# A change to a kernel

A Trainium2 kernel in raw Bass. Each change is traced through the code before it is run; then its result is given, and at the end why.

## The inputs

From the reference program:

~~~python
kernel_name = 'mk_gnn_resnorm_d4_gnn_r32_f0b73e'
~~~

The reference program's inputs, by name, type and shape:

~~~text
x: float32 [3125, 128]
src: int32 [100000]
dst: int32 [100000]
edge_attr_32: float32 [100000, 32]
edge_type_9: int32 [100000]
edge_weight: float32 [100000]
L0_gnn_W1: float32 [128, 128]
L0_gnn_b1: float32 [128]
L0_gnn_W2: float32 [128, 128]
L0_gnn_b2: float32 [128]
L1_gnn_Wq: float32 [128, 128]
L1_gnn_bq: float32 [128]
L1_gnn_Wk: float32 [128, 128]
L1_gnn_bk: float32 [128]
L1_gnn_Wv: float32 [128, 128]
L1_gnn_bv: float32 [128]
L1_gnn_We: float32 [32, 128]
L1_gnn_Wskip: float32 [128, 128]
L1_gnn_bskip: float32 [128]
L1_gnn_W1: float32 [128, 128]
L1_gnn_b1: float32 [128]
L1_gnn_W2: float32 [128, 128]
L1_gnn_b2: float32 [128]
L3_gnn_weights: float32 [3, 18, 128, 128]
L3_gnn_biases: float32 [3, 18, 128]
~~~

## The kernel

This version passes the check below. Parts that the changes do not touch are left out, as marked.

~~~python
from contextlib import ExitStack
import numpy as np
import concourse.bass as bass
from concourse import mybir
ALU = mybir.AluOpType
ACT = mybir.ActivationFunctionType
F32 = mybir.dt.float32
I32 = mybir.dt.int32
U16 = mybir.dt.uint16
BF16 = mybir.dt.bfloat16
AX = mybir.AxisListType
P = 128
D = 128
N = 3125
E = 100000
BLOCKS = -(-N // P)
ROWS = BLOCKS * P
# ... lines 18 to 20 left out
CHUNK = 5
CHUNKS = BLOCKS // CHUNK
CW = CHUNK * D
# ... lines 24 to 31 left out
HEADS = 4
HEAD = D // HEADS
EDGE_DIM = 32
AW = D + HEADS
# ... lines 36 to 44 left out
REGIONS = 4
# ... lines 46 to 58 left out
EPS = 1e-5
BANK = 512
assert 2 * GROUP * (RING - 4) >= BLOCKS - 1 + GROUP and PAIRS_PAD % 24 == 0 and PAIRS_PAD + 2 * GROUP <= PAIR_COLS and BLOCKS % CHUNK == 0 and TILES % (2 * SCAT) == 0
assert ROWS % NODES == 0 and KEYS <= P and SPLITS % REGIONS == 0 and REGIONS * REGION <= 8 * BANK and CHUNK_W * (REGIONS - 1) >= GROUP
class Memory:
    spent = []
    def __init__(self, nc, stack):
        self.nc, self.stack = nc, stack
    @classmethod
    def clear(cls, nc):
        nc.clear_and_free_semaphores(cls.spent)
        nc.all_engine_barrier()
        cls.spent = []
    def sb(self, name, shape, dt=F32):
        return self.stack.enter_context(self.nc.sbuf_tensor(name, shape, dt))
    def sem(self, name):
        s = self.nc.alloc_semaphore(name)
        Memory.spent.append(s)
        return s
class Chain:
    def __init__(self, eng, sem, start=0):
        self.eng, self.sem, self.start, self.n = eng, sem, start, 0
# ... lines 81 to 96 left out
        consts, packed, counted, summed, flagged = (m.sem(n) for n in (
            "consts", "packed", "counted", "fall_sum", "flagged"))
        order, moved = m.sem("rec_order"), S["attr_moved"]
        blank, raw_in, in_place, turned, kept = m.sem("w_blank"), m.sem("raw_in"), S["w_in_place"], m.sem("w_turned"), m.sem("w_kept")
# ... lines 101 to 106 left out
        block = stack.enter_context(nc.Block())
# ... lines 108 to 192 left out
            link(dve.tensor_copy(flag_f[:, :], S["ps"][0:1, 0:1]))
# ... lines 194 to 196 left out
            dve.tensor_copy(S["w_l0"][:, :], S["ps"][:, BANK:BANK + 2 * D]).then_inc(kept, 1)
            dve.wait_ge(kept, 1)
        @block.tensor
        def _(pe):
            pe.wait_ge(counted, 1)
            pe.wait_ge(placed, 4)
            pe.matmul(S["ps"][:, 0:1], S["ones"][:, :], nfall[:, :], start=True, stop=True).then_inc(summed, 1)
            pe.wait_ge(raw_in, 32)
            for k in range(2):
                last = pe.transpose(S["ps"][:, BANK + k * D:BANK + (k + 1) * D], raw_w12[:, k, :], S["ident"][:, :])
            last.then_inc(turned, 1)
# ... lines 208 to 215 left out
        at = m.sb(name + "_at", [P, TILES])
# ... lines 217 to 219 left out
        first = m.sb(name + "_first", [P, 1])
        ranked, prefixed, order, again = (m.sem(name + n) for n in ("_ranked", "_prefixed", "_order", "_again"))
        rv = S["rec"][:, :].rearrange("p (c r) -> p c r", r=REC)
        STEPS = 5
        block = stack.enter_context(nc.Block())
# ... lines 225 to 241 left out
                step(dve.tensor_tensor(first[:, :], S["ps"][:, 0:1], total[:, :], ALU.add))
                step(dve.tensor_tensor(total[:, :], S["ps"][:, 1:2], total[:, :], ALU.add))
# ... lines 244 to 251 left out
        def _(pe):
            with pe.Fori(0, keys) as i:
                pe.wait_ge(ranked, i + 1)
                last = rank[:, TILES - 1:TILES]
                pe.matmul(S["ps"][:, 0:1], S["strict"][:, :], last, start=True, stop=True)
                pe.matmul(S["ps"][:, 1:2], S["ones"][:, :], last, start=True, stop=True).then_inc(prefixed, 1)
def scatter_records(nc, S, name, target, attr_from=None, attr_to=None):
# ... lines 259 to 263 left out
        copied = [m.sem(f"{name}_copied{h}") for h in range(2)]
# ... lines 265 to 268 left out
        block = stack.enter_context(nc.Block())
# ... lines 270 to 300 left out
            def _(act):
                act.wait_ge(S["attr_moved"], 32)
                act.dma_start(attr_from.rearrange("(a n) d -> a (n d)", a=P), attr_to.rearrange("(a n) d -> a (n d)", a=P)).then_inc(aside, 16)
            @block.sync
            def _(sp):
                sp.wait_ge(aside, 16)
                whole = attr_from.rearrange("(p c) d -> p c d", p=P)
                def one_round(i, again):
                    for h in range(2):
                        if again:
                            sp.wait_ge(sent[h], i * per)
                        sp.dma_start(feats[:, h * SCAT * EDGE_DIM:(h + 1) * SCAT * EDGE_DIM].rearrange("p (c d) -> p c d", d=EDGE_DIM),
                                     whole[:, bass.ds(i * (2 * SCAT) + h * SCAT, SCAT), :]).then_inc(fetched[h], 16)
                one_round(0, False)
                with sp.Fori(1, SCAT_ROUNDS) as i:
                    one_round(i, True)
# ... lines 317 to 319 left out
        block = stack.enter_context(nc.Block())
        @block.sync
        def _(sp):
            sp.dma_start(S["rec"][:, :], dram["rec_by_dst"].rearrange("(p c) r -> p (c r)", p=P)).then_inc(moved, 16)
            sp.wait_ge(moved, 16)
RECORD_PARTS = {"index": 6, "link": 302, "l0": 70, "m0": 30, "project": 22, "maxima": 82, "weigh": 100, "m1": 42, "l2": 76, "norm": 0}
# ... lines 326 to 328 left out
    first = sum(RECORD_PARTS[n] for n in names[:names.index(stage)])
    return first, first + RECORD_PARTS[stage]
class Stair:
    def __init__(self, m, S, name, per, pair_blocks, outputs, stored=False):
# ... lines 333 to 352 left out
        self.split = m.sb(name + "_split", [P, SPLIT_BLOCKS]) if self.windows else None
        self.columns = m.sb(name + "_columns", [P, self.steps_of])
        self.turned_columns = m.sb(name + "_rowsteps", [self.steps_of, P], I32)
def index_stage(nc, S, dram, tag, node_field, records, specs, send=None):
    with ExitStack() as stack:
# ... lines 358 to 362 left out
        ready, spread, tiled, stepped, flipped, listed = (m.sem(tag + n) for n in (
            "_iota", "_spread", "_tiled", "_stepped", "_flipped", "_listed"))
        got = [m.sem(f"{tag}_got{k}") for k in range(len(stairs))]
        order, built, turned, kept, filed, saved = (m.sem(tag + n) for n in (
# ... lines 367 to 369 left out
        block = stack.enter_context(nc.Block())
# ... lines 371 to 418 left out
                        link(dve.tensor_scalar(below[:, :], S["ps"][:, 0:TILES], s.held[:, c:c + 1], 0.0, ALU.is_lt, ALU.add,
                                               accum_out=s.count[:, blocks + c:blocks + c + 1]))
                link(dve.tensor_tensor(s.climb[:, :], s.climb[:, :], S["ps"][:, 0:TILES], ALU.add))
# ... lines 422 to 457 left out
                dve.tensor_copy(s.turned_columns[:, :], S["ps"][0:s.steps_of, (3 + 4 * k) * BANK:(3 + 4 * k) * BANK + P]).then_inc(listed, 1)
# ... lines 459 to 508 left out
        def _(act):
            for n, (s, array, what) in enumerate(outputs):
                act.wait_ge(turned, n + 1)
                act.activation(array[:, :], turn_of(n, s.cols), ACT.Copy).then_inc(kept, 1)
            act.wait_ge(kept, len(outputs))
def sort_by_block(nc, S, dram):
# ... lines 515 to 517 left out
    with ExitStack() as stack:
# ... lines 519 to 528 left out
        through = m.sb("sb_through", [ROWS3, TILES])
        first = m.sb("sb_first", [ROWS3, 1])
        before = m.sb("sb_before", [ROWS3, 1])
# ... lines 532 to 534 left out
        order, ready, marked, added, asked, told, split, spread, ranked, chose = (m.sem("sb_" + n) for n in (
# ... lines 536 to 538 left out
        ps = S["ps"]
        block = stack.enter_context(nc.Block())
# ... lines 541 to 557 left out
                dve.tensor_scalar_mul(digit_of[lo:lo + 32, :], S["ident"][lo:lo + 32, lo:lo + BLOCKS], value).then_inc(ready, 1)
# ... lines 559 to 597 left out
        def _(act):
            act.wait_ge(ready, 8)
            act.activation(chosen[:, :, :], digit_of[:, :].unsqueeze(2).to_broadcast([ROWS3, BLOCKS, P]), ACT.Copy).then_inc(spread, 1)
# ... lines 601 to 625 left out
def send_records(pool, S, dram, stage):
    first, last = part_of(stage)
    send_some(pool, S, dram, first, last)
    if last == TILES:
        pool.wait_ge(S["sent"], 16 * TILES)
def link_nodes(nc, S, dram):
    WHOLE, REST = divmod(W_GROUPS, W_WAYS)
    MAIN = KEYS // 16 * 16
    with ExitStack() as stack:
# ... lines 635 to 643 left out
        evicted, saved = ([m.sem(f"ln_{n}{r}") for r in range(REGIONS)] for n in ("evicted", "saved"))
        ps, steps = S["ps"], S["win_steps"]
        block = stack.enter_context(nc.Block())
        @block.gpsimd
        def _(pool):
            tiles = dram["attr"].rearrange("(t e) d -> t (e d)", e=P)
            first, last = part_of("link")
# ... lines 651 to 720 left out
        def _(sp):
            with sp.Fori(0, SPLITS // REGIONS) as i:
                for r in range(REGIONS):
                    sp.wait_ge(evicted[r], i + 1)
                    for lo, hi in ((0, MAIN), (MAIN, KEYS)):
                        for k in range(2):
                            sp.dma_start(dram["linked"][k, bass.ds(i * (REGIONS * CHUNK_W) + r * CHUNK_W, CHUNK_W), lo:hi, :].rearrange("w k s -> k w s"),
                                         out[lo:hi, r, :].rearrange("k (w a s) -> k w a s", a=2, s=P)[:, :, k, :]).then_inc(saved[r], 16)
            for r in range(REGIONS):
                sp.wait_ge(saved[r], 64 * (SPLITS // REGIONS + 1))
def linked_sum(nc, S, dram, tag, which, weights=None, biases=None):
    WAYS = 4
    with ExitStack() as stack:
# ... lines 734 to 737 left out
        cleared, summed, copied, counted = (m.sem(f"{tag}_{n}") for n in ("cleared", "summed", "copied", "counted"))
        ps, half = S["ps"], ROWS // 2
        table = dram["linked"][which].rearrange("w (n h) s -> (w n) (h s)", n=NODES)
        block = stack.enter_context(nc.Block())
# ... lines 742 to 749 left out
        def _(sp):
            fetch(sp, 0, half)
            if weights is not None:
                last = weights.shape[0] - 1
                sp.dma_start(S["ms_w"][:, :].rearrange("p (r h) -> p r h", h=D), weights[last].rearrange("r e h -> e r h")).then_inc(S["ms_loaded"], 16)
                sp.dma_start(S["ms_b"][:, :], biases[last].rearrange("(a r) h -> a (r h)", a=1).to_broadcast([P, RW])).then_inc(S["ms_loaded"], 16)
        @block.scalar
        def _(act):
            fetch(act, half, ROWS)
# ... lines 759 to 776 left out
        def _(dve):
            dve.memset(ps[:, :], 0.0).then_inc(cleared, 1)
            if which == 0:
# ... lines 780 to 785 left out
                sums = S["sums"][:, :].rearrange("p (b w) -> p b w", w=AW)
# ... lines 787 to 791 left out
        def _(pool):
            send_records(pool, S, dram, tag)
# ... lines 794 to 796 left out
    _, values = nc.values_load_multi_w_load_instructions(
        S[name + "_steps"][0:1, bass.ds(start + base, GROUP)], engines=[eng], min_val=0, max_val=limits[table],
        skip_runtime_bounds_check_because="counts of blocks and tiles, capped when they were made")
    return values
def gather_sum(nc, S, dram, tag, name, table, index, fresh=True, back=False):
# ... lines 802 to 805 left out
    with ExitStack() as stack:
# ... lines 807 to 810 left out
        summed, heated = ([m.sem(f"{tag}_{n}{q}") for q in range(WAYS)] for n in ("summed", "hot"))
        cleared, numbered = m.sem(tag + "_cleared"), m.sem(tag + "_numbered")
        loc, ps = S[name + "_loc"], S["ps"]
        iota = ps[:, 7 * BANK:7 * BANK + P]
        area = ps[:, 7 * BANK + P:7 * BANK + P + PIECE]
        if back:
            y = m.sb(tag + "_y", [P, 2, HW])
            product, biased = m.sem(tag + "_product"), m.sem(tag + "_biased")
            saved = [m.sem(f"{tag}_saved{k}") for k in range(2)]
# ... lines 820 to 825 left out
            fetched, stored, carried, ready, climbing, tiled, got_rows, stepped, flipped, listed, order, packed, built, flat, placed, filed = (
# ... lines 827 to 834 left out
        block = stack.enter_context(nc.Block())
# ... lines 836 to 867 left out
        def _(act):
            if back:
                keep_rows(act, 1, 0, ROWS_BEFORE)
                for n, (array, k, lo, hi) in enumerate(flats):
                    act.wait_ge(flat, n + 1)
                    act.activation(array[:, lo:hi], free[:, 0:hi - lo], ACT.Copy).then_inc(placed, 1)
                keep_rows(act, 1, ROWS_BEFORE, BLOCKS)
                act.wait_ge(placed, len(flats))
# ... lines 876 to 898 left out
        def _(dve):
# ... lines 900 to 906 left out
            def bias(b):
# ... lines 908 to 963 left out
            else:
                with dve.Fori(0, WHOLE) as i:
                    for k in range(RING):
                        dve.wait_ge(summed[k % WAYS], i * (RING // WAYS) + (k // WAYS + 1))
                        compare(k % WAYS, start_of(i, k))
                for k in range(REST):
                    dve.wait_ge(summed[k % WAYS], (WHOLE * RING + k) // WAYS + 1)
                    compare(k % WAYS, start_of(WHOLE, k))
        @block.tensor
        def _(pe):
            for q in range(WAYS):
                pe.sem_inc(summed[q], 1)
            if fresh:
                pe.wait_ge(cleared, 1)
            def landed_group(i, k, lands, pairs=GROUP):
# ... lines 979 to 987 left out
                last.then_inc(summed[q], 1)
            def lands_in(n):
                return max(0, min(GROUP, TILES - n * GROUP))
            def rows_of(b, n):
                pe.wait_ge(heated[n % WAYS], n // WAYS + 1)
                for k in range(PIECES):
                    if b or k:
                        pe.wait_ge(biased, b * PIECES + k)
                    pe.matmul(area, S["x_t"][:, b * D:(b + 1) * D], S["ms_w"][:, HW + k * PIECE:HW + (k + 1) * PIECE],
                              start=True, stop=True).then_inc(product, 1)
            def flatten(n):
                array, k, lo, hi = flats[n]
                pe.wait_ge(built, k + 1)
                for at in range(lo, hi, P):
                    tall = min(P, hi - at)
                    last = pe.transpose(free[:, at - lo:at - lo + tall], wide[0:tall, k, at:at + P], S["ident"][0:tall, 0:tall])
                last.then_inc(flat, 1)
                pe.wait_ge(placed, n + 1)
            if back:
                for n in range(GROUPS):
# ... lines 1008 to 1011 left out
                    if n == FLIP_AT:
                        pe.wait_ge(stepped, 1)
                        pe.transpose(free[0:s.steps_of, 0:P], s.columns[:, :], S["ident"][:, :]).then_inc(flipped, 1)
                        pe.wait_ge(listed, 1)
                    if n in flat_at:
                        flatten(flat_at[n])
            else:
                with pe.Fori(0, WHOLE) as i:
                    for k in range(RING):
                        landed_group(i, k, GROUP)
                for n in range(WHOLE * RING, GROUPS):
# ... lines 1023 to 1145 stand in the diff
    chunks = list(zip(cuts[:-1], cuts[1:]))
    with ExitStack() as stack:
        m = Memory(nc, stack)
        links = m.sb("f_links", [P, WAYS, ROWS])
        agg_t, hid_t = m.sb("f_aggT", [P, WIDE * D]), m.sb("f_hidT", [P, WIDE * D])
        t, t2 = m.sb("f_t", [P, WIDE * D]), m.sb("f_t2", [P, WIDE * D])
        stats, moments = m.sb("f_stats", [P, WIDE, 6]), m.sb("f_moments", [P, WIDE, 2])
        var, root, rstd = (m.sb("f" + n, [P, WIDE]) for n in ("_var", "_root", "_rstd"))
        landed = [m.sem(f"f_landed{q}") for q in range(WAYS)]
        cleared, summed, turned, kept, hidden, active, product, biased, gelued, varied, rooted, order, normed = (
            m.sem("f_" + n) for n in ("cleared", "summed", "turned", "kept", "hidden", "active", "product", "biased",
                                      "gelued", "varied", "rooted", "order", "normed"))
        ps, half = S["ps"], ROWS // 2
        w1, w2 = S["w_l1"][:, 0, :], S["w_l1"][:, 1, :]
        b2 = S["b_row"][:, 5 * D:6 * D]
        table = dram["linked"][1].rearrange("w (n h) s -> (w n) (h s)", n=NODES)
        block = stack.enter_context(nc.Block())
        def area(c):
            return ps[:, 7 * BANK:7 * BANK + (chunks[c][1] - chunks[c][0]) * D]
# ... lines 1165 to 1168 left out
        def load(eng, b, lo, hi):
            if b < BLOCKS:
                if b >= WAYS:
                    eng.wait_ge(summed, b - WAYS + 1)
                eng.dma_start(links[:, b % WAYS, lo:hi], table[b * P:(b + 1) * P, lo:hi]).then_inc(landed[b % WAYS], 16)
        @block.sync
        def _(sp):
            for b in range(BLOCKS):
                load(sp, b, 0, half)
            last = weights.shape[0] - 1
            sp.dma_start(S["ms_w"][:, :].rearrange("p (r h) -> p r h", h=D), weights[last].rearrange("r e h -> e r h")).then_inc(S["ms_loaded"], 16)
            sp.dma_start(S["ms_b"][:, :], biases[last].rearrange("(a r) h -> a (r h)", a=1).to_broadcast([P, RW])).then_inc(S["ms_loaded"], 16)
        @block.gpsimd
        def _(pool):
            send_records(pool, S, dram, "m1")
            send_records(pool, S, dram, "l2")
        @block.scalar
        def _(act):
            def keep(c):
                act.wait_ge(turned, c + 1)
                act.activation(agg_t[:, 0:width(c)], area(c), ACT.Copy).then_inc(kept, 1)
            def hide(c):
                act.wait_ge(hidden, c + 1)
                act.activation(hid_t[:, 0:width(c)], area(c), ACT.Gelu_apprx_tanh, bias=S["b_col"][:, 1:2]).then_inc(active, 1)
            def gelu(c):
                act.wait_ge(biased, c + 1)
                act.activation(t2[:, 0:width(c)], t[:, 0:width(c)], ACT.Gelu_apprx_tanh).then_inc(gelued, 1)
            def take_root(c):
                act.wait_ge(varied, c + 1)
                act.activation(root[:, :], var[:, :], ACT.Sqrt).then_inc(rooted, 1)
# ... lines 1199 to 1211 left out
        def _(pe):
            def turn(c):
                if c:
                    pe.wait_ge(biased, c)
                for j in range(chunks[c][1] - chunks[c][0]):
                    last = pe.transpose(area(c)[:, j * D:(j + 1) * D], rows("skip", c)[:, j * D:(j + 1) * D], S["ident"][:, :])
                last.then_inc(turned, 1)
            def widen(c):
                pe.wait_ge(kept, c + 1)
                pe.matmul(area(c), w1, agg_t[:, 0:width(c)], start=True, stop=True).then_inc(hidden, 1)
            def narrow(c):
                pe.wait_ge(active, c + 1)
                for j in range(chunks[c][1] - chunks[c][0]):
                    last = pe.matmul(area(c)[:, j * D:(j + 1) * D], hid_t[:, j * D:(j + 1) * D], w2, start=True, stop=True)
                last.then_inc(product, 1)
            def gather(b):
# ... lines 1228 to 1231 left out
                last.then_inc(summed, 1)
# ... lines 1233 to 1237 left out
            for c, (lo, hi) in enumerate(chunks):
                pe.wait_ge(normed, c + 1)
# ... lines 1240 to 1244 left out
            pe.wait_ge(summed, BLOCKS)
        @block.vector
        def _(dve):
            link = Chain(dve, order)
            dve.memset(ps[:, 0:BLOCKS * D], 0.0).then_inc(cleared, 1)
            dve.memset(var[:, :], 1.0).then_inc(cleared, 1)
            dve.wait_ge(cleared, 2)
            for c, (lo, hi) in enumerate(chunks):
                n, now = hi - lo, t[:, 0:width(c)]
                dve.wait_ge(product, c + 1)
                dve.tensor_tensor(now.rearrange("p (b d) -> p b d", d=D), area(c).rearrange("p (b d) -> p b d", d=D),
                                  b2.unsqueeze(1).to_broadcast([P, n, D]), ALU.add).then_inc(biased, 1)
                dve.wait_ge(gelued, c + 1)
                link(dve.tensor_tensor(now, t2[:, 0:width(c)], rows("skip", c), ALU.add))
                link(dve.tensor_tensor(now, now, rows("x", c), ALU.add))
                for b in range(n):
                    last = dve.bn_stats(stats[:, b, :], t[:, b * D:(b + 1) * D])
                link(last)
                dve.nop(nofuse=True)
                for b in range(n):
                    last = dve.bn_aggr(moments[:, b, :], stats[:, b, :])
                link(last)
                dve.tensor_scalar_add(var[:, 0:n], moments[:, 0:n, 1], EPS).then_inc(varied, 1)
                dve.wait_ge(rooted, c + 1)
                link(dve.reciprocal(rstd[:, :], root[:, :]))
                for b in range(n):
                    last = dve.tensor_scalar(S["x"][:, (lo + b) * D:(lo + b + 1) * D], t[:, b * D:(b + 1) * D], moments[:, b, 0:1],
# ... lines 1272 to 1338 stand in the diff
    STEPS = -(-PAIRS // STEP)
    WHOLE, TAIL = divmod(STEPS, WAYS)
    with ExitStack() as stack:
        m = Memory(nc, stack)
        kv = m.sb("sc_kv", [P, WAYS, STEP, 2 * D])
        kve = m.sb("sc_kve", [P, WAYS, 2, STEP * D])
        attr = m.sb("sc_attr", [P, WAYS, STEP * EDGE_DIM])
# ... lines 1346 to 1349 left out
        landed, featured, placed, turned, kept, heated, product, added, multiplied, scored, saved = (
            [m.sem(f"sc_{n}{h}") for h in range(WAYS)] for n in ("landed", "featured", "placed", "turned",
            "kept", "heated", "product", "added", "multiplied", "scored", "saved"))
        spread = [m.sem(f"sc_spread{h}") for h in range(WAYS)]
        cleared = m.sem("sc_cleared")
        ps = S["ps"]
        block = stack.enter_context(nc.Block())
# ... lines 1357 to 1360 left out
        def qe(q):
            return ps[:, (q % 2) * 2 * BANK:(q % 2) * 2 * BANK + STEP * D]
        def feat(q):
            return ps[:, (q % 2) * 2 * BANK + BANK:(q % 2) * 2 * BANK + BANK + STEP * D]
        def turn(q):
            return ps[:, (4 + q % 2) * BANK:(4 + q % 2) * BANK + P]
        def spread_loc(q):
            return ps[:, (6 + q % 2) * BANK:(6 + q % 2) * BANK + STEP * P]
# ... lines 1369 to 1371 left out
        def _(pool):
            for n in range(WHOLE * WAYS + TAIL):
                i, q = divmod(n, WAYS)
                pool.wait_ge(added[q], i + 1)
                pool.nop(nofuse=True)
                for j in range(size(n)):
                    c = n * STEP + j
                    pool.indirect_dma_start(out=kv[:, q, j, :], out_offset=None, in_=dram["kv"],
                                            in_offset=bass.IndirectOffsetOnAxis(ap=S["d_src"][:, c:c + 1], axis=0)).then_inc(landed[q], 16)
        @block.sync
        def _(sp):
            for n in range(STEPS):
                i, q = divmod(n, WAYS)
                sp.wait_ge(turned[q], i + 1)
                sp.dma_start(attr[:, q, :].rearrange("p (k d) -> p k d", d=EDGE_DIM),
                             dram["attr_pairs"][n * STEP:(n + 1) * STEP, :, :].rearrange("k e d -> e k d")).then_inc(featured[q], 16)
                sp.wait_ge(spread[q], i + 1)
                sp.dma_start(locr[0:1, q, :], dram["loc"][n * STEP:(n + 1) * STEP, :].rearrange("(a k) e -> a (k e)", a=1)).then_inc(placed[q], 16)
        @block.scalar
        def _(act):
            def turn_out(n):
                i, q = divmod(n, WAYS)
                act.wait_ge(turned[q], i + 2)
                before_last(act, product, q, i)
                act.activation(attr_t[:, q % 2, :], turn(q), ACT.Copy).then_inc(kept[q], 1)
# ... lines 1397 to 1486 left out
def softmax_maxima(nc, S, dram):
    L = PAIRS_PAD
    HR = HEADS * PAIR_BLOCKS
    with ExitStack() as stack:
        m = Memory(nc, stack)
        turn = m.sb("mx_turn", [P, HR, P])
# ... lines 1493 to 1508 left out
        turned, kept, stored, loaded, order, asked, told, ready, exped, shared, done = (m.sem("mx_" + n) for n in (
# ... lines 1510 to 1512 left out
        ps = S["ps"]
        HALF_T = 14
        block = stack.enter_context(nc.Block())
# ... lines 1516 to 1539 left out
        def _(pool):
            send_records(pool, S, dram, "maxima")
# ... lines 1542 to 1645 left out
def weigh_values(nc, S, dram):
# ... lines 1647 to 1650 left out
    with ExitStack() as stack:
# ... lines 1652 to 1654 left out
        landed, summed, heated, weighed = ([m.sem(f"wv_{n}{q}") for q in range(WAYS)] for n in ("landed", "summed", "hot", "weighed"))
# ... lines 1656 to 1658 left out
        ps = S["ps"]
        iota = ps[:, 7 * BANK:7 * BANK + P]
        block = stack.enter_context(nc.Block())
# ... lines 1662 to 1664 left out
        def _(sp):
            for n in range(GROUPS):
                i, q = divmod(n, WAYS)
                sp.wait_ge(summed[q], i + 1)
                sp.dma_start(ve[:, q].rearrange("p (s k) d -> p s (k d)", s=2), dram["ve"][2 * n:2 * n + 2, :, :].rearrange("s e x -> e s x")).then_inc(landed[q], 16)
# ... lines 1670 to 1685 left out
        def _(pool):
            send_records(pool, S, dram, "weigh")
# ... lines 1688 to 1708 left out
            dve.tensor_tensor(S["skip"][:, :], S["skip"][:, :], ps[:, 0:BLOCKS * D], ALU.add).then_inc(added, 1)
# ... lines 1710 to 1729 left out
def residual_norm(nc, S, dram, tag, light, out=None):
    with ExitStack() as stack:
        m = Memory(nc, stack)
        t = m.sb(tag + "_t", [P, BLOCKS * D])
        stats = m.sb(tag + "_stats", [P, BLOCKS, 6])
        moments = m.sb(tag + "_moments", [P, BLOCKS, 2])
        var, root, rstd = (m.sb(tag + n, [P, BLOCKS]) for n in ("_var", "_root", "_rstd"))
        varied, rooted, order, normed, saved = (m.sem(f"{tag}_{n}") for n in ("varied", "rooted", "order", "normed", "saved"))
        block = stack.enter_context(nc.Block())
        @block.vector
        def _(dve):
# ... lines 1741 to 1743 left out
            sums = S["ps"][:, 0:BLOCKS * D].rearrange("p (b d) -> p b d", d=D)
# ... lines 1745 to 1763 left out
        def _(act):
            act.wait_ge(varied, 1)
            act.activation(root[:, :], var[:, :], ACT.Sqrt).then_inc(rooted, 1)
        if out is not None:
            @block.sync
            def _(sp):
                whole, cut = (BLOCKS - 1) * P, BLOCKS // 2
                for lo, hi in ((0, cut), (cut, BLOCKS - 1)):
                    sp.wait_ge(normed, hi)
                    sp.dma_start(out[lo * P:hi * P, :].rearrange("(b p) d -> p b d", p=P),
                                 S["x"][:, lo * D:hi * D].rearrange("p (b d) -> p b d", d=D)).then_inc(saved, 16)
                sp.wait_ge(normed, BLOCKS)
                sp.dma_start(out[whole:N, :], S["x"][0:N - whole, (BLOCKS - 1) * D:]).then_inc(saved, 16)
                sp.wait_ge(saved, 48)
def norm_and_messages(nc, S, dram):
    AREAS = 4
    LISTED_AT, FLAT_AT = 3, 5
    with ExitStack() as stack:
# ... lines 1782 to 1786 left out
        turned, kept, product, biased = (m.sem("ms_" + n) for n in ("turned", "kept", "product", "biased"))
        saved = [m.sem(f"ms_saved{k}") for k in range(3)]
        carried, packed, built, flat, placed = (m.sem("ms_" + k) for k in ("carried", "packed", "built", "flat", "placed"))
        stats = m.sb("n2_stats", [P, BLOCKS, 6])
        moments = m.sb("n2_moments", [P, BLOCKS, 2])
        var, root, rstd = (m.sb("n2_" + n, [P, BLOCKS]) for n in ("var", "root", "rstd"))
        varied, rooted, n_order, normed = (m.sem("n2_" + n) for n in ("varied", "rooted", "order", "normed"))
        ps = S["ps"]
        flattening = ps[:, 6 * BANK:6 * BANK + TILES]
        by_dst = dram["rec_by_dst"].rearrange("(t e) r -> t (e r)", e=P)
        block = stack.enter_context(nc.Block())
# ... lines 1798 to 1803 left out
        def _(sp):
            sp.dma_start(tile_rows[:, 0:full, :], by_dst[0:full * P, :].rearrange("(c p) r -> p c r", p=P)).then_inc(carried, 16)
            sp.dma_start(tile_rows[0:rest, full, :], by_dst[full * P:TILES, :]).then_inc(carried, 16)
            for b in range(0, BLOCKS, 2):
                keep_rows(sp, b)
            for k in range(3):
                sp.wait_ge(saved[k], 16 * ((BLOCKS + 2 - k) // 3))
        @block.gpsimd
        def _(pool):
            send_records(pool, S, dram, "norm")
        @block.scalar
        def _(act):
            def keep(c):
                act.wait_ge(turned, c + 1)
                act.activation(S["x_t"][:, c * CW:(c + 1) * CW], ps[:, 0:CW], ACT.Copy).then_inc(kept, 1)
            def take_root(c):
                act.wait_ge(varied, c + 1)
                act.activation(root[:, c * CHUNK:(c + 1) * CHUNK], var[:, c * CHUNK:(c + 1) * CHUNK], ACT.Sqrt).then_inc(rooted, 1)
# ... lines 1822 to 1836 left out
        def _(pe):
            def turn(c):
                pe.wait_ge(normed, (c + 1) * CHUNK)
                if c:
                    pe.wait_ge(kept, c)
                for b in range(CHUNK):
                    last = pe.transpose(ps[:, b * D:(b + 1) * D], S["x"][:, c * CW + b * D:c * CW + (b + 1) * D], S["ident"][:, :])
                last.then_inc(turned, 1)
# ... lines 1845 to 1866 left out
        def _(dve):
# ... lines 1868 to 1879 left out
            def front(c):
# ... lines 1881 to 1888 left out
                dve.tensor_scalar_add(var[:, part], moments[:, part, 1], EPS).then_inc(varied, 1)
            def back(c):
                part = slice(c * CHUNK, (c + 1) * CHUNK)
                dve.wait_ge(rooted, c + 1)
                step(dve.reciprocal(rstd[:, part], root[:, part]))
                for b in range(c * CHUNK, (c + 1) * CHUNK):
                    dve.tensor_scalar(x[:, b, :], tv[:, b, :], moments[:, b, 0:1], rstd[:, b:b + 1],
                                      ALU.subtract, ALU.mult).then_inc(normed, 1)
# ... lines 1897 to 1901 left out
            for b in range(BLOCKS):
# ... lines 1903 to 1906 left out
                if b >= 3:
                    dve.wait_ge(saved[b % 3], 16 * (b // 3))
                for k in range(PIECES):
                    n = b * PIECES + k
                    dve.wait_ge(product, n + 1)
                    dve.tensor_tensor(y[:, b % 3, k * PIECE:(k + 1) * PIECE], area(n),
                                      S["ms_b"][:, k * PIECE:(k + 1) * PIECE], ALU.add).then_inc(biased, 1)
                if b == LISTED_AT:
                    list_rows()
            dve.wait_ge(biased, BLOCKS * PIECES)
            dve.wait_ge(normed, BLOCKS)
            dve.wait_ge(built, 1)
def gnn_kernel(nc, ins, out):
    def scratch(name, shape, dt=F32):
        return nc.dram_tensor(name, shape, dt, kind="Internal").ap()
    dram = {
# ... lines 1923 to 1926 left out
        "node": scratch("node", [PAIR_COLS * P + P]), "src_firsts": scratch("src_firsts", [TILES]), "kv": scratch("kv", [ROWS, 2 * D]),
# ... lines 1928 to 1930 left out
    Memory.spent = []
    with ExitStack() as stack:
        m = Memory(nc, stack)
        S = {
            "ident": m.sb("ident", [P, P]), "strict": m.sb("strict", [P, P]), "ones": m.sb("ones", [P, P]),
            "col": m.sb("col", [P, P]), "part": m.sb("part", [P, 1]), "flag": m.sb("flag_i", [1, 1], I32),
            "x": m.sb("x_rows", [P, BLOCKS * D]),
            "dst_loc": m.sb("dst_loc", [P, PAIR_COLS]), "d_src": m.sb("d_src", [P, PAIR_COLS], I32),
            "dst_steps": m.sb("dst_steps", [1, 3 * PAIR_COLS], I32),
            "w_l0": m.sb("w_l0", [P, 2 * D]), "w_qkvs": m.sb("w_qkvs", [P, 4 * D]), "w_l1": m.sb("w_l1", [P, 2, D]),
            "w_e": m.sb("w_e", [P, 4 * D]), "b_col": m.sb("b_col", [P, 2]), "b_row": m.sb("b_row", [P, 6 * D]),
            "rec": m.sb("rec", [P, TILES * REC]), "pos": m.sb("pos", [P, TILES], I32),
            "sent": nc.alloc_semaphore("records_sent"),
            "ps": stack.enter_context(nc.psum_tensor("ps", [P, 8 * BANK], F32)),
# ... lines 1945 to 1951 stand in the diff
            unsorted = nc.values_load(S["flag"][0:1, 0:1], min_val=0, max_val=EDGES)
            with nc.If(unsorted > 0):
                for eng in (nc.gpsimd, nc.scalar, nc.tensor, nc.vector, nc.sync):
                    eng.nop(nofuse=True)
                sort_by_key(nc, S, "bydst", 1, ROWS, 0)
                scatter_records(nc, S, "bydst", dram["rec_by_dst"], dram["attr_given"], dram["attr"])
                reload_records(nc, S, dram)
            with ExitStack() as joined:
                j = Memory(nc, joined)
                S["firsts"] = j.sb("firsts", [1, TILES])
                sort_by_block(nc, S, dram)
                S["win_key"], S["win_lo"], S["win_w"] = (j.sb("win_" + n, [P, W_COLS]) for n in ("key", "lo", "w"))
                S["win_steps"] = j.sb("win_steps", [1, (2 * W_BLOCKS + SPLIT_BLOCKS) * P], I32)
                S["dst_tile"] = j.sb("pair_tiles", [P, PAIR_BLOCKS], I32)
                index_stage(nc, S, dram, "ix", 1, dram["rec_by_dst"],
                            [("win", NODES, W_BLOCKS, [(S["win_lo"], "low"), (S["win_key"], "key"), (S["win_w"], "weight")]),
# ... lines 1968 to 1983 stand in the diff
        Memory.clear(nc)
        tables = [dram[k].rearrange("n (r d) -> (n r) d", d=D) for k in ("y_forward", "y_back")]
        with ExitStack() as last:
            r = Memory(nc, last)
            S["src_loc"] = r.sb("src_loc", [P, PAIR_COLS])
            S["d_msg"], S["s_msg"] = (r.sb(n, [P, TILES], I32) for n in ("d_msg", "s_msg"))
            S["src_steps"] = r.sb("src_steps", [1, 3 * PAIR_COLS], I32)
            with ExitStack() as third:
                t = Memory(nc, third)
                S["ms_w"], S["ms_b"], S["x_t"] = (t.sb("ms_" + n, [P, width]) for n, width in (("w", RW), ("b", RW), ("xT", ROWS)))
# ... lines 1994 to 2017 left out
~~~

## The check

Each version is built for the chip and then run in the instruction-level simulator with its race detector on. The run must end, and the outputs must be finite and agree with the reference within bounds. A version can fail by a data race, a semaphore race, a deadlock, NaN or inf, wrong values, a read of memory that it has not written, or a refusal by the build. The simulator fills memory that was never written with NaN and refuses most reads of bytes that still belong to an earlier tile.

## Change 1, to the kernel above

~~~diff
--- before.py
+++ after.py
@@ -1023,123 +1023,167 @@
                     landed_group(WHOLE, n - WHOLE * RING, lands_in(n), size(n))
             for q in range(WAYS):
                 pe.wait_ge(summed[q], GROUPS // WAYS + (q < GROUPS % WAYS) + 1)
-def layer_norm(dve, link, S, rooted, root_of, t, out_of):
-    for b in range(CHUNK):
-        last = dve.bn_stats(S["stats"][:, b, :], t[:, b * D:(b + 1) * D])
-    link(last)
-    dve.nop(nofuse=True)
-    for b in range(CHUNK):
-        last = dve.bn_aggr(S["moments"][:, b, :], S["stats"][:, b, :])
-    link(last)
-    dve.tensor_scalar_add(S["var"][:, :], S["moments"][:, :, 1], EPS).then_inc(S["var_ready"], 1)
-    dve.wait_ge(rooted, root_of)
-    link(dve.reciprocal(S["rstd"][:, :], S["root"][:, :]))
-    for b in range(CHUNK):
-        last = dve.tensor_scalar(out_of(b), t[:, b * D:(b + 1) * D], S["moments"][:, b, 0:1],
-                                 S["rstd"][:, b:b + 1], ALU.subtract, ALU.mult)
-    return last
 def chunk_of(tensor, i, width=D):
     return tensor[:, bass.ds(i * (CHUNK * width), CHUNK * width)]
-def mlp_layer(nc, S, dram, tag, first):
+def mlp_and_project(nc, S, dram):
     with ExitStack() as stack:
         m = Memory(nc, stack)
-        den = m.sb(tag + "_den", [P, CHUNK, 1]) if first else None
-        agg = m.sb(tag + "_agg", [P, 2, CW]) if first else None
-        agg_t = m.sb(tag + "_aggT", [P, 2, CW])
-        hid_t = m.sb(tag + "_hidT", [P, 2, CW])
-        t = m.sb(tag + "_t", [P, CW])
-        t2 = m.sb(tag + "_t2", [P, CW])
-        S["stats"] = m.sb(tag + "_stats", [P, CHUNK, 6])
-        S["moments"] = m.sb(tag + "_moments", [P, CHUNK, 2])
-        S["var"], S["root"], S["rstd"] = (m.sb(tag + n, [P, CHUNK]) for n in ("_var", "_root", "_rstd"))
-        S["var_ready"] = m.sem(tag + "_varready")
-        averaged, turned, kept, hidden, active, product, biased, gelued, rooted, order, normed = (
-            m.sem(f"{tag}_{n}") for n in ("averaged", "turned", "kept", "hidden", "active", "product", "biased",
-                                          "gelued", "rooted", "order", "normed"))
+        den, agg = m.sb("m_den", [P, CHUNKS, CHUNK]), m.sb("m_agg", [P, CHUNKS, CW])
+        agg_t, hid_t = m.sb("m_aggT", [P, 2, CW]), m.sb("m_hidT", [P, 2, CW])
+        t, stats, moments = m.sb("m_t", [P, CW]), m.sb("m_stats", [P, CHUNK, 6]), m.sb("m_moments", [P, CHUNK, 2])
+        var, root, rstd = (m.sb("m_" + n, [P, CHUNK]) for n in ("var", "root", "rstd"))
+        x_t, kv = m.sb("qkv_xT", [P, CW]), m.sb("qkv_kv", [P, 2, CHUNK, 2 * D])
+        order, averaged, turned, kept, hidden, active, product, biased, varied, rooted, normed = (
+            m.sem("m_" + n) for n in ("order", "averaged", "turned", "kept", "hidden", "active", "product", "biased",
+                                      "varied", "rooted", "normed"))
+        flipped, copied, projected, drained, split = (m.sem("qkv_" + n) for n in ("flipped", "copied", "projected", "drained", "split"))
+        saved = [m.sem(f"qkv_saved{k}") for k in range(2)]
         ps, half = S["ps"], CW // 2
-        w1 = S["w_l0"][:, 0:D] if first else S["w_l1"][:, 0, :]
-        w2 = S["w_l0"][:, D:2 * D] if first else S["w_l1"][:, 1, :]
-        b1 = S["b_col"][:, 0:1] if first else S["b_col"][:, 1:2]
-        b2 = S["b_row"][:, 4 * D:5 * D] if first else S["b_row"][:, 5 * D:6 * D]
+        turning = ps[:, 0:CW]
         up = ps[:, 2 * BANK:4 * BANK].rearrange("p (a n) -> p a n", a=2)[:, :, 0:half]
+        down = ps[:, 4 * BANK:4 * BANK + CW]
+        outs = ps[:, 6 * BANK:8 * BANK].rearrange("p (k n) -> p k n", k=2)
         block = stack.enter_context(nc.Block())
-        def mixed(c):
-            return agg[:, c % 2, :] if first else S["skip"][:, c * CW:(c + 1) * CW]
+        @block.gpsimd
+        def _(pool):
+            send_records(pool, S, dram, "m0")
+            send_records(pool, S, dram, "project")
         @block.vector
         def _(dve):
             link = Chain(dve, order)
             def average(c):
                 sums = S["sums"][:, c * CHUNK * AW:(c + 1) * CHUNK * AW].rearrange("p (b w) -> p b w", w=AW)
-                if c:
-                    dve.wait_ge(averaged, c)
-                if c >= 2:
-                    dve.wait_ge(turned, c - 1)
-                link(dve.tensor_scalar_max(den[:, :, 0], sums[:, :, D], 1.0))
-                link(dve.reciprocal(den[:, :, 0], den[:, :, 0]))
-                dve.tensor_tensor(mixed(c).rearrange("p (b d) -> p b d", d=D), sums[:, :, 0:D],
-                                  den[:, :, :].to_broadcast([P, CHUNK, D]), ALU.mult).then_inc(averaged, 1)
-            if first:
-                average(0)
-            for c in range(CHUNKS):
-                if first and c + 1 < CHUNKS:
-                    average(c + 1)
+                link(dve.tensor_scalar_max(den[:, c, :], sums[:, :, D], 1.0))
+                link(dve.reciprocal(den[:, c, :], den[:, c, :]))
+                dve.tensor_tensor(agg[:, c, :].rearrange("p (b d) -> p b d", d=D), sums[:, :, 0:D],
+                                  den[:, c, :].unsqueeze(2).to_broadcast([P, CHUNK, D]), ALU.mult).then_inc(averaged, 1)
+            def norm(c):
                 x = S["x"][:, c * CW:(c + 1) * CW]
                 dve.wait_ge(product, c + 1)
-                dve.tensor_tensor(t[:, :].rearrange("p (b d) -> p b d", d=D),
-                                  ps[:, 4 * BANK:4 * BANK + CW].rearrange("p (b d) -> p b d", d=D),
-                                  b2.unsqueeze(1).to_broadcast([P, CHUNK, D]), ALU.add).then_inc(biased, 1)
-                if first:
-                    dve.wait_ge(biased, c + 1)
-                else:
-                    dve.wait_ge(gelued, c + 1)
-                    link(dve.tensor_tensor(t[:, :], t2[:, :], mixed(c), ALU.add))
+                dve.tensor_tensor(t[:, :].rearrange("p (b d) -> p b d", d=D), down.rearrange("p (b d) -> p b d", d=D),
+                                  S["b_row"][:, 4 * D:5 * D].unsqueeze(1).to_broadcast([P, CHUNK, D]), ALU.add).then_inc(biased, 1)
+                dve.wait_ge(biased, c + 1)
                 link(dve.tensor_tensor(t[:, :], t[:, :], x, ALU.add))
-                layer_norm(dve, link, S, rooted, c + 1, t,
-                           lambda b: S["x"][:, c * CW + b * D:c * CW + (b + 1) * D]).then_inc(normed, 1)
+                for b in range(CHUNK):
+                    last = dve.bn_stats(stats[:, b, :], t[:, b * D:(b + 1) * D])
+                link(last)
+                dve.nop(nofuse=True)
+                for b in range(CHUNK):
+                    last = dve.bn_aggr(moments[:, b, :], stats[:, b, :])
+                link(last)
+                dve.tensor_scalar_add(var[:, :], moments[:, :, 1], EPS).then_inc(varied, 1)
+                dve.wait_ge(rooted, c + 1)
+                link(dve.reciprocal(rstd[:, :], root[:, :]))
+                for b in range(CHUNK):
+                    last = dve.tensor_scalar(x[:, b * D:(b + 1) * D], t[:, b * D:(b + 1) * D], moments[:, b, 0:1],
+                                             rstd[:, b:b + 1], ALU.subtract, ALU.mult)
+                last.then_inc(normed, 1)
                 dve.wait_ge(normed, c + 1)
-        @block.gpsimd
-        def _(pool):
-            send_records(pool, S, dram, tag)
+            def drain(c):
+                if c >= 2:
+                    dve.wait_ge(saved[c % 2], 16 * (c // 2))
+                for b in range(CHUNK):
+                    n = c * CHUNK + b
+                    dve.wait_ge(projected, n + 1)
+                    dve.tensor_tensor(S["q"][:, n * D:(n + 1) * D], outs[:, n % 2, 0:D], S["b_row"][:, 0:D], ALU.add)
+                    dve.tensor_tensor(S["skip"][:, n * D:(n + 1) * D], outs[:, n % 2, 3 * D:4 * D], S["b_row"][:, 3 * D:4 * D], ALU.add)
+                    dve.tensor_tensor(kv[:, c % 2, b, :], outs[:, n % 2, D:3 * D], S["b_row"][:, D:3 * D], ALU.add).then_inc(drained, 1)
+                dve.wait_ge(drained, (c + 1) * CHUNK)
+                dve.engine_nop().then_inc(split, 1)
+            for c in range(CHUNKS):
+                average(c)
+            for c in range(CHUNKS):
+                norm(c)
+                if c:
+                    drain(c - 1)
+            drain(CHUNKS - 1)
         @block.tensor
         def _(pe):
             def turn(c):
-                if first:
-                    pe.wait_ge(averaged, c + 1)
+                pe.wait_ge(averaged, c + 1)
+                if c >= 4:
+                    pe.wait_ge(copied, c - 3)
                 for b in range(CHUNK):
-                    last = pe.transpose(ps[:, b * D:(b + 1) * D], mixed(c)[:, b * D:(b + 1) * D], S["ident"][:, :])
+                    last = pe.transpose(turning[:, b * D:(b + 1) * D], agg[:, c, b * D:(b + 1) * D], S["ident"][:, :])
                 last.then_inc(turned, 1)
-            turn(0)
-            for c in range(CHUNKS):
+            def widen(c):
                 pe.wait_ge(kept, c + 1)
                 for a in range(2):
-                    last = pe.matmul(up[:, a, :], w1, agg_t[:, c % 2, a * half:(a + 1) * half], start=True, stop=True)
+                    last = pe.matmul(up[:, a, :], S["w_l0"][:, 0:D], agg_t[:, c % 2, a * half:(a + 1) * half], start=True, stop=True)
                 last.then_inc(hidden, 1)
-                if c + 1 < CHUNKS:
-                    turn(c + 1)
+            def narrow(c):
                 pe.wait_ge(active, c + 1)
                 if c:
                     pe.wait_ge(biased, c)
                 for b in range(CHUNK):
-                    last = pe.matmul(ps[:, 4 * BANK + b * D:4 * BANK + (b + 1) * D], hid_t[:, c % 2, b * D:(b + 1) * D], w2,
+                    last = pe.matmul(down[:, b * D:(b + 1) * D], hid_t[:, c % 2, b * D:(b + 1) * D], S["w_l0"][:, D:2 * D],
                                      start=True, stop=True)
                 last.then_inc(product, 1)
+            def project(c):
+                pe.wait_ge(kept, min(c + 4, CHUNKS))
+                pe.wait_ge(normed, c + 1)
+                for b in range(CHUNK):
+                    last = pe.transpose(turning[:, b * D:(b + 1) * D], S["x"][:, (c * CHUNK + b) * D:(c * CHUNK + b + 1) * D], S["ident"][:, :])
+                last.then_inc(flipped, 1)
+                pe.wait_ge(copied, c + 1)
+                for b in range(CHUNK):
+                    n = c * CHUNK + b
+                    if n >= 2:
+                        pe.wait_ge(drained, n - 1)
+                    pe.matmul(outs[:, n % 2, :], x_t[:, b * D:(b + 1) * D], S["w_qkvs"][:, :], start=True, stop=True).then_inc(projected, 1)
+            turn(0)
+            widen(0)
+            turn(1)
+            for c in range(CHUNKS):
+                narrow(c)
+                if c + 1 < CHUNKS:
+                    widen(c + 1)
+                if c + 2 < CHUNKS:
+                    turn(c + 2)
+                if c:
+                    project(c - 1)
+            project(CHUNKS - 1)
         @block.scalar
         def _(act):
             def keep(c):
                 act.wait_ge(turned, c + 1)
-                act.activation(agg_t[:, c % 2, :], ps[:, 0:CW], ACT.Copy).then_inc(kept, 1)
+                if c >= 2:
+                    act.wait_ge(hidden, c - 1)
+                act.activation(agg_t[:, c % 2, :], turning, ACT.Copy).then_inc(kept, 1)
+            def hide(c):
+                act.wait_ge(hidden, c + 1)
+                if c >= 2:
+                    act.wait_ge(product, c - 1)
+                act.activation(hid_t[:, c % 2, :].rearrange("p (a n) -> p a n", a=2), up, ACT.Relu, bias=S["b_col"][:, 0:1]).then_inc(active, 1)
+            def take_root(c):
+                act.wait_ge(varied, c + 1)
+                act.activation(root[:, :], var[:, :], ACT.Sqrt).then_inc(rooted, 1)
+            def copy(c):
+                act.wait_ge(flipped, c + 1)
+                if c:
+                    act.wait_ge(projected, c * CHUNK)
+                act.activation(x_t[:, :], turning, ACT.Copy).then_inc(copied, 1)
             keep(0)
+            hide(0)
+            keep(1)
             for c in range(CHUNKS):
-                act.wait_ge(hidden, c + 1)
-                act.activation(hid_t[:, c % 2, :].rearrange("p (a n) -> p a n", a=2), up,
-                               ACT.Relu if first else ACT.Gelu_apprx_tanh, bias=b1).then_inc(active, 1)
                 if c + 1 < CHUNKS:
-                    keep(c + 1)
-                if not first:
-                    act.wait_ge(biased, c + 1)
-                    act.activation(t2[:, :], t[:, :], ACT.Gelu_apprx_tanh).then_inc(gelued, 1)
-                act.wait_ge(S["var_ready"], c + 1)
-                act.activation(S["root"][:, :], S["var"][:, :], ACT.Sqrt).then_inc(rooted, 1)
+                    hide(c + 1)
+                if c + 2 < CHUNKS:
+                    keep(c + 2)
+                take_root(c)
+                if c:
+                    copy(c - 1)
+            copy(CHUNKS - 1)
+            act.wait_ge(copied, CHUNKS)
+        @block.sync
+        def _(sp):
+            for c in range(CHUNKS):
+                sp.wait_ge(split, c + 1)
+                sp.dma_start(dram["kv"][c * (CHUNK * P):(c + 1) * (CHUNK * P), :].rearrange("(b p) d -> p b d", p=P),
+                             kv[:, c % 2]).then_inc(saved[c % 2], 16)
+            for k in range(2):
+                sp.wait_ge(saved[k], 16 * ((CHUNKS + 1 - k) // 2))
 def mlp_and_linked_sum(nc, S, dram, weights, biases):
     WAYS, WIDE = 4, 4
     cuts = [0] + list(range(1, BLOCKS, WIDE)) + [BLOCKS]
@@ -1272,67 +1316,6 @@
                                              rstd[:, b:b + 1], ALU.subtract, ALU.mult)
                 last.then_inc(normed, 1)
                 dve.wait_ge(normed, c + 1)
-def project(nc, S, dram):
-    with ExitStack() as stack:
-        m = Memory(nc, stack)
-        x_t = m.sb("qkv_xT", [P, 2, CW])
-        kv = m.sb("qkv_kv", [P, 2, CHUNK, 2 * D])
-        turned, kept, product, split, drained = (m.sem("qkv_" + n) for n in ("turned", "kept", "product", "split", "drained"))
-        saved = [m.sem(f"qkv_saved{k}") for k in range(2)]
-        ps = S["ps"]
-        outs = ps[:, 2 * BANK:(2 + CHUNK) * BANK].rearrange("p (b n) -> p b n", b=CHUNK)
-        block = stack.enter_context(nc.Block())
-        @block.gpsimd
-        def _(pool):
-            send_records(pool, S, dram, "project")
-        @block.scalar
-        def _(act):
-            for c in range(CHUNKS):
-                act.wait_ge(turned, c + 1)
-                if c >= 2:
-                    act.wait_ge(product, (c - 1) * CHUNK)
-                act.activation(x_t[:, c % 2, :], ps[:, 0:CW], ACT.Copy).then_inc(kept, 1)
-            act.wait_ge(kept, CHUNKS)
-        @block.tensor
-        def _(pe):
-            def turn(c):
-                if c:
-                    pe.wait_ge(kept, c)
-                for b in range(CHUNK):
-                    last = pe.transpose(ps[:, b * D:(b + 1) * D], S["x"][:, (c * CHUNK + b) * D:(c * CHUNK + b + 1) * D], S["ident"][:, :])
-                last.then_inc(turned, 1)
-            turn(0)
-            for c in range(CHUNKS):
-                if c + 1 < CHUNKS:
-                    turn(c + 1)
-                else:
-                    pe.wait_ge(kept, c + 1)
-                for b in range(CHUNK):
-                    if c:
-                        pe.wait_ge(drained, (c - 1) * CHUNK + b + 1)
-                    pe.matmul(outs[:, b, :], x_t[:, c % 2, b * D:(b + 1) * D], S["w_qkvs"][:, :], start=True, stop=True).then_inc(product, 1)
-        @block.vector
-        def _(dve):
-            for c in range(CHUNKS):
-                if c >= 2:
-                    dve.wait_ge(saved[c % 2], (c // 2) * 16)
-                for b in range(CHUNK):
-                    at = (c * CHUNK + b) * D
-                    dve.wait_ge(product, c * CHUNK + b + 1)
-                    dve.tensor_tensor(S["q"][:, at:at + D], outs[:, b, 0:D], S["b_row"][:, 0:D], ALU.add)
-                    dve.tensor_tensor(S["skip"][:, at:at + D], outs[:, b, 3 * D:4 * D], S["b_row"][:, 3 * D:4 * D], ALU.add)
-                    last = dve.tensor_tensor(kv[:, c % 2, b, :], outs[:, b, D:3 * D], S["b_row"][:, D:3 * D], ALU.add)
-                    last.then_inc(drained, 1)
-                dve.wait_ge(drained, (c + 1) * CHUNK)
-                dve.engine_nop().then_inc(split, 1)
-        @block.sync
-        def _(sp):
-            for c in range(CHUNKS):
-                sp.wait_ge(split, c + 1)
-                sp.dma_start(dram["kv"][c * (CHUNK * P):(c + 1) * (CHUNK * P), :].rearrange("(b p) d -> p b d", p=P),
-                             kv[:, c % 2]).then_inc(saved[c % 2], 16)
-            for k in range(2):
-                sp.wait_ge(saved[k], 16 * ((CHUNKS + 1 - k) // 2))
 def scores(nc, S, dram):
     STEP = P // EDGE_DIM
     WAYS = 6
@@ -1945,7 +1928,6 @@
         }
         with ExitStack() as first:
             f = Memory(nc, first)
-            S["sums"] = f.sb("sums", [P, BLOCKS * AW])
             S["attr_moved"], S["w_in_place"] = f.sem("attr_moved"), f.sem("w_in_place")
             S["zero"] = f.sb("zero", [P, EDGE_DIM])
             load_and_record(nc, S, dram, ins)
@@ -1968,16 +1950,17 @@
                              ("dst", P, PAIR_BLOCKS, [(S["dst_loc"], "local"), (S["d_src"], "source")], True)],
                             send="index")
                 link_nodes(nc, S, dram)
-            linked_sum(nc, S, dram, "l0", 0)
-            mlp_layer(nc, S, dram, "m0", True)
-        Memory.clear(nc)
         S["skip"] = m.sb("skip", [P, BLOCKS * D])
         with ExitStack() as layer:
             a = Memory(nc, layer)
             S["alpha"] = a.sb("alpha_cols", [P, HEADS, PAIR_COLS])
             with ExitStack() as early:
                 S["q"] = Memory(nc, early).sb("q", [P, BLOCKS * D])
-                project(nc, S, dram)
+                with ExitStack() as summed:
+                    S["sums"] = Memory(nc, summed).sb("sums", [P, BLOCKS * AW])
+                    linked_sum(nc, S, dram, "l0", 0)
+                    mlp_and_project(nc, S, dram)
+                Memory.clear(nc)
                 scores(nc, S, dram)
             softmax_maxima(nc, S, dram)
             weigh_values(nc, S, dram)
~~~

### Trace

1. Hunks in order.
- Hunk 1 removes `layer_norm` and `mlp_layer` and adds `mlp_and_project`. SBUF: `den`, `agg`, `agg_t`, `hid_t`, `t`, `x_t`, `kv` and the small statistics. PSUM: `turning` banks 0-1, `up` 2-3, `down` 4-5, `outs` 6-7. Semaphores: eleven `m_`, five `qkv_`, two `saved`.
- Hunk 2 removes `project`, with `outs` in banks 2-6 and a double `x_t`.
- Hunk 3 drops the early allocation of `S["sums"]`.
- Hunk 4 moves `linked_sum`, the new stage and `Memory.clear` inside `early`, after `skip`, `alpha` and `q`.

2. Sizes. N = 3125 gives BLOCKS 25, CHUNKS 5, CW 640, half 320. `turning` is 640 fp32: four transposes fill bank 0 and the fifth lies in bank 1. `up` holds 320 in each of banks 2 and 3. `down` is four blocks in bank 4, one in bank 5. Each `outs[:, k, :]` is exactly 512 fp32, one bank, so no matmul crosses a bank, the limit the Trainium skill sets for one matmul output. Every matmul has `start=True, stop=True`, so no group depends on bits cleared by another.

3. `turning` has two users now: can a transpose overwrite unread data? PE order is turn0, widen0, turn1, then narrow(c), widen(c+1), turn(c+2), project(c-1).
- turn1 follows widen0, which waits `kept` 1. turn2 follows widen1 (`kept` 2). turn3 follows widen2 (`kept` 3).
- project0 follows turn3 and waits `kept` min(4,5) = 4, so keep3 has read it. It then waits `copied` 1 before its matmuls.
- turn4 (c=2) follows that and repeats `copied` 1. project1 waits `kept` 5.
- project2, 3 and 4 each follow a `copied` wait of the previous project.
Each overwrite in banks 0-1 sits behind a completed ACT read, so there is neither stale data nor a bank conflict there.

4. `up` and `agg_t`. widen(c+1) rewrites `up` after narrow(c), which waits `active` c+1, the increment of hide(c)'s read. keep(c) reuses slot c%2 after `hidden` c-1: keep2 waits 1, keep4 waits 3, which are widen0 and widen2. These match the slots.

5. `hid_t` and `down`. hide2 waits `product` 1, so narrow0 has read slot 0; hide4 waits 3. narrow(c) rewrites `down` after `biased` c, which norm(c-1)'s read of it increments. Both reuses are held by counts that equal the previous user.

6. `x_t` went from two buffers to one. Does copy(c) overwrite data still being multiplied? `act.wait_ge(projected, c * CHUNK)`: copy1 waits 5, copy4 waits 20, all matmuls of the preceding chunk. The matmuls wait `copied` c+1. That answers the lost second buffer.

7. `outs` went from five banks to two. Matmul n waits `drained` n-1: n=2 waits 1, the drain of n=0; n=24 waits 23, the drain of n=22, same bank. `drained` is attached to the third of three DVE reads; the other two precede it on the engine, which the Trainium skill calls a strict FIFO. DVE reads bank n%2 after `projected` n+1, while PE can only be in the other bank.

8. Deadlock? Heads of all queues:
- DVE: five averages, norm0, norm1, drain0, norm2, drain1, and so on, drain4 last.
- ACT: keep0, hide0, keep1, then hide(c+1), keep(c+2), root(c), copy(c-1).
- At c=1 PE: narrow1 needs `active` 2 and `biased` 1; both come from hide1 and norm0. turn3 goes before project0. project0 needs keep3, which ACT issues before root1 and copy0: available. It needs `normed` 1; root0 was given at c=0.
- project0's matmul n=2 needs `drained` 1; drain0 follows norm1; norm1 needs `product` 2 (done) and root1, which ACT issues before copy0. Met.
- ACT at c=2 waits `hidden` 4 for hide3; PE reaches widen3 after project0, which DVE is draining. root2 needs norm2, which needs narrow2, ahead of widen3. Met.
- c=3: widen4 comes after project1; that needs drain1, after norm2, whose root2 ACT gave before copy1. Met.
- Tail: narrow4, project3, project4; ACT root4, copy3, copy4; DVE norm4, drain3, drain4. norm4 needs only narrow4 and root4. drain4 waits project4, which has `normed` 5.
No cycle remains.

9. `kv` and stores. drain2 waits `saved[0]` 16, drain4 waits 32, drain3 waits `saved[1]` 16. SP issues c after `split` c+1, and `split` follows `drained` (c+1)*5. No two stores share a semaphore in flight: store 2 comes after drain2, which waited for store 0. Final waits are 48 and 32, as three and two stores give.

10. DVE statistics. The add to `t` waits `biased`; `link` separates the rest by the pattern of the passing stages, though `Chain`'s body is left out. `t` and `rstd` are rewritten only after `normed` c+1. `var` is rewritten after `rooted` c. `root` is rewritten after `varied` c+1, which follows `normed` c and so the earlier reciprocal. `den` has its own columns per chunk and its reciprocal is linked before the multiply. The broadcast with `unsqueeze(2)` is a form used in `sort_by_block`. Each DVE add takes at most one PSUM input.

11. Moved reads. `S["sums"]` is now made just before `linked_sum`, the printed writer; no earlier printed line uses it. `w_l0` and `w_qkvs` come from earlier stages, and the removed blocks contained no wait on a load of them. `S["zero"]` is freed before `linked_sum`; whether its unprinted lines touch it is not visible. `q` and `skip` are written for all 25 blocks, and `drained` 25 covers them before `scores`.

12. Moved clear. Could an increment still be pending? The final values are all waited: `averaged`, `turned`, `hidden`, `active`, `kept`, `product`, `biased`, `varied`, `rooted`, `normed`, `flipped`, `copied`, `projected`, `drained`, `split`, `saved`. Stages before the clear now hold six more `m_`/`qkv_` semaphores than `mlp_layer` took, plus none elsewhere; the total is unprinted but the growth is small.

13. Space. New neighbours during `linked_sum` are `skip` and `q` at 12.8 KB each and `alpha`; the new stage holds about 39 KB: `agg` 12.8, `kv` 10.2, `agg_t` and `hid_t` 10.2, `t` and `x_t` 5. The total cannot be formed exactly, but the printed large tensors leave wide room under roughly 208 KiB.

14. Records. `m0` then `project` on the pool queue keep the order of `RECORD_PARTS`, so ranges 30 and 22 stay consecutive.

15. Weighing: no fault follows from the printed lines. The riskiest access is the shared `turning`, with project0 overwriting turn3's output; `pe.wait_ge(kept, min(c + 4, CHUNKS))` closes it. What remains is the unprinted part of `linked_sum` and the semaphore total. The forecast is a pass.

Verdict before the run: it passes the check (chance of passing: 87 in 100).

### Result

The version passed the check.

## Why change 1 passed

A near version failed with a data race:

~~~text
PsumBankConflict: PSUM bank conflict (core 0): PE WRITE(ps) and the earlier Activation READ(ps) both use PSUM bank 0, partitions 0-31, and nothing orders them: the earlier instruction is Activation instruction #387 and engine PE is only synchronized with Activation instructions through #385.
Prior Instruction I-5054 : ACT Activation wait:S[m_hidden]>=2 out=[dt.float32@m_aggT_set+640:[[1280, 128], [1, 640]]] in=[dt.float32@ps_set:[[4096, 128], [1, 640]], 0, 1, 0] func=ActivationFunctionType.Copy  update:S[m_kept]++1
[cut]
~~~

From that version to this one:

~~~diff
--- before.py
+++ after.py
@@ -1121,5 +1121,5 @@
                 last.then_inc(product, 1)
             def project(c):
-                pe.wait_ge(kept, min(c + 3, CHUNKS))
+                pe.wait_ge(kept, min(c + 4, CHUNKS))
                 pe.wait_ge(normed, c + 1)
                 for b in range(CHUNK):
~~~

The place most easily broken is `turning` in banks 0-1, written by both `turn` and `project`. On PE, `turn(3)` comes just before `project(0)`, whose transposes overwrite those banks, so `project(0)` must follow the read by `keep(3)`, the fourth increment of `kept`. `pe.wait_ge(kept, min(c + 4, CHUNKS))` asks for 4 there and 5 for `project(1)`, after `turn(4)`. Later projects follow the previous project's `copied` wait.

The near version asked `c + 3`, only 3 at `project(0)`, which `keep(2)` already satisfies. The message's prior read waits `S[m_hidden]>=2` and writes `m_aggT_set+640`: slot 1 and `hidden` c-1 = 2 give `keep(3)`. The PE write is not printed as an instruction; likely it is `project(0)`'s first transpose. The limit #385 fits `take_root(0)`, reached through `normed` 1 (likely, if two activations, `hide(2)` and `keep(3)`, follow it).

The deciding rule, from the message and the Trainium skill's PSUM page, is that two engines touching one bank and quadrant must be ordered. The other PSUM and operand-buffer reuses are held by `active` c+1 (for `up`), `hidden` c-1, `product` c-1, `biased` c, `projected` c*5, `drained` n-1 and, for `kv`, `saved`.

The trace in hindsight. The forecast was right. Step 3 decided it: it ran PE to `turn(3)` before `project(0)` and found `kept` 4 necessary, exactly the count the near version lacked. Recounted: six extra semaphores (18 against 12), final `saved` values 48 and 32, 39 KB or so for the stage. Steps that rested on left-out lines: 10 on `Chain`'s body, 11 on `linked_sum`'s unprinted lines and `S["zero"]`, 12 on the semaphore total, 13 on the space total. The result settles these for the build and the simulator; nothing on the chip was run.

To carry over. When two stages are merged so that two producers on one engine share a PSUM area, list that engine's issue order and check that each overwrite waits for the read of the area's latest prior write, counting producers that now run ahead.
